# A change to a kernel

A Trainium2 kernel in raw Bass. Each change is traced through the code before it is run; then its result is given, and at the end why.

## The inputs

From the reference program:

~~~python
kernel_name = 'mk_cond_seq_d4_seqx_r8_79cba3'
~~~

The reference program's inputs, by name, type and shape:

~~~text
x: float32 [32, 128, 144]
cond_1152: float32 [32, 144]
L0_cond_P: float32 [144, 64]
L0_cond_W: float32 [2016, 144]
L0_cond_b: float32 [2016]
L1_cond_qkv_w: float32 [144, 432]
L1_cond_qkv_b: float32 [432]
L1_cond_proj_w: float32 [144, 144]
L1_cond_proj_b: float32 [144]
L1_cond_fc1_w: float32 [144, 576]
L1_cond_fc1_b: float32 [576]
L1_cond_fc2_w: float32 [576, 144]
L1_cond_fc2_b: float32 [144]
L1_cond_ada_w: float32 [144, 864]
L1_cond_ada_b: float32 [864]
L2_cond_g1: float32 [1]
L2_cond_g2: float32 [1]
L2_cond_qkv_w: float32 [432, 144]
L2_cond_qkv_b: float32 [432]
L2_cond_qg: float32 [1]
L2_cond_kg: float32 [1]
L2_cond_proj_w: float32 [144, 144]
L2_cond_proj_b: float32 [144]
L2_cond_fc1_w: float32 [576, 144]
L2_cond_fc1_b: float32 [576]
L2_cond_fc2_w: float32 [144, 576]
L2_cond_fc2_b: float32 [144]
L2_cond_ada_w: float32 [864, 144]
L2_cond_ada_b: float32 [864]
L3_cond_w_adaln: float32 [144, 864]
L3_cond_b_adaln: float32 [864]
L3_cond_w_qkv: float32 [144, 432]
L3_cond_b_qkv: float32 [432]
L3_cond_w_proj: float32 [144, 144]
L3_cond_b_proj: float32 [144]
L3_cond_w_gate: float32 [144, 4]
L3_cond_w1: float32 [4, 144, 576]
L3_cond_b1: float32 [4, 576]
L3_cond_w2: float32 [4, 576, 144]
L3_cond_b2: float32 [4, 144]
~~~

## The kernel

This version passes the check below. Parts that the changes do not touch are left out, as marked.

~~~python
from contextlib import ExitStack
import numpy as np
import concourse.bass as bass
from concourse import mybir
F32 = mybir.dt.float32
BF16 = mybir.dt.bfloat16
ACT = mybir.ActivationFunctionType
ALU = mybir.AluOpType
AX = mybir.AxisListType
P = 128
B = 32
T = 128
D = 144
DT = D - P
H = 16
DH = D // H
HID = 4 * D
MT = 5
HL = HID - 4 * P
R = 64
E = 4
L = 3
G = 4
PAIRS = B // 2
SLOT = 64
# ... lines 26 to 37 stand in the diff
    with ctx:
        def sb(name, shape, dt=F32):
            return ctx.enter_context(nc.sbuf_tensor(name, shape, dt))
        def sem(name):
            return ctx.enter_context(nc.semaphore(name))
        bank = [ctx.enter_context(nc.psum_tensor(f"bank{i}", [P, 512], F32)) for i in range(8)]
        x_all = sb("x_all", [P, B, D])
        gate_all = sb("gate_all", [P, 2, B, D])
        ident = sb("ident", [P, P])
        identb = sb("identb", [P, P], BF16)
        w_main = [sb(f"w_main{l}", [P, MAIN_W[l]]) for l in range(L)]
        w_tail = [sb(f"w_tail{l}", [DT + 1, TAIL_W[l]]) for l in range(L)]
        w_last = [sb(f"w_last{l}", [HL + 1, LAST_W[l]]) for l in range(L)]
        mod = sb("mod", [P, L, 4, B])
        modt = sb("modt", [DT, L, 4, B])
        mean_all = sb("mean_all", [P, B])
        rstd_all = sb("rstd_all", [P, B])
        var_all = sb("var_all", [P, B])
        stats = sb("stats", [P, 2, 6])
        aggr = sb("aggr", [P, 2, 2])
        mhalf = sb("mhalf", [P, 1])
# ... lines 59 to 62 left out
        w_in = [sem(f"w_in{l}") for l in range(L)]
        ones_ready = sem("ones_ready")
# ... lines 65 to 515 left out
        def variance(dve, rms, both, b, done, ms, count):
            if rms:
                nc.vector.scalar_tensor_tensor(out=both[:, 1:2], in0=both[:, 0:1], scalar=both[:, 0:1], in1=both[:, 1:2], op0=ALU.mult, op1=ALU.add).then_inc(ms, 1)
                dve.wait_ge(ms, count + 1)
                nc.vector.tensor_scalar(var_all[:, bass.ds(b, 1)], both[:, 1:2], 1e-24 / D, None, ALU.max).then_inc(done, 1)
            else:
                nc.vector.tensor_copy(mean_all[:, bass.ds(b, 1)], both[:, 0:1])
                nc.vector.tensor_scalar(var_all[:, bass.ds(b, 1)], both[:, 1:2], 1e-6, None, ALU.add).then_inc(done, 1)
        with ExitStack() as c:
# ... lines 525 to 559 left out
            with nc.Block() as block:
# ... lines 561 to 567 left out
                            nc.tensor.transpose(b_tp[0:DT, T:2 * T], hn[:, w, P:D], ident[:, :]).then_inc(S["ht_mm"], 1)
# ... lines 569 to 585 left out
                            nc.tensor.matmul(b_mm[:, 0:3 * D], ht1[:, w, :], w_tail[0][:, 0:3 * D], start=False, stop=True).then_inc(S["qkv_mm"], 1)
# ... lines 587 to 591 left out
                            nc.tensor.matmul(b_pj[:, 0:D], at1[:, u, :], w_tail[0][:, 3 * D:4 * D], start=False, stop=True).then_inc(S["proj_mm"], 1)
# ... lines 593 to 596 left out
                    def step(b, u, front=True, middle=True, sums=True, last=True):
                        w = 1 - u
                        if middle:
                            act.wait_ge(S["sub_done"], b + 1)
                            nc.scalar.activation(prob[:, u, :, :], score[:, u, :, :], ACT.Exp, scale=SM).then_inc(S["exp_done"], 1)
                        if front:
                            act.wait_ge(S["qkv_mm"], b + 2)
                            nc.scalar.copy(qkv[:, w, :], b_mm[:, 0:3 * D]).then_inc(S["qkv_done"], 1)
                        if last:
                            act.wait_ge(S["y_mm"], b - 1)
                            nc.scalar.copy(at0[:, u, :], b_ty[:, 0:T]).then_inc(S["y_done"], 1)
                            nc.scalar.copy(at1[0:DT, u, :], b_ty[0:DT, T:2 * T]).then_inc(S["y_done"], 1)
# ... lines 609 to 611 left out
                    def step(b, u, front=True, middle=True, sums=True, last=True):
                        w = 1 - u
                        if middle:
                            pool.wait_ge(S["exp_done"], b + 1)
                            if sums and last:
                                pool.wait_ge(S["pvsum_mm"], b - 1)
                            nc.gpsimd.tensor_tensor(pv_prod[:, u, :, :, :], prob[:, u, :, :].rearrange("p h k -> p k h").unsqueeze(3).to_broadcast([P, H, H, DH]),
                                                    qkv[:, u, 2 * D:3 * D].rearrange("p (k d) -> p k d", d=DH).unsqueeze(2).to_broadcast([P, H, H, DH]), ALU.mult).then_inc(S["pv_done"], 1)
                        if last:
                            pool.wait_ge(S["var_new"], b - 1)
                            nc.gpsimd.tensor_tensor(rstd_all[:, bass.ds(b - 2, 1)], var_all[:, bass.ds(b - 2, 1)], mhalf[:, :], ALU.pow).then_inc(S["rstd_new"], 1)
# ... lines 623 to 626 left out
                    def step(b, u, front=True, middle=True, sums=True, last=True):
                        if not sums:
                            return
                        w = 1 - u
                        sp.wait_ge(S["out_done"], b)
                        sp.dma_start(turned[b - 1].rearrange("h t d -> t h d"), out_h[:, w, :].rearrange("p (h d) -> p h d", d=DH)).then_inc(S["turn_out"], 16)
                        sp.wait_ge(S["turn_out"], b * 16)
                        sp.dma_start(y[:, w, :], turned[b - 1].rearrange("h t d -> (h t d)").rearrange("(p q) -> p q", q=D)).then_inc(S["turn_in"], 16)
                    drive(nc.sync, step)
                @block.vector
                def _(dve):
                    def step(b, u, front=True, middle=True, sums=True, last=True):
# ... lines 639 to 641 left out
                            nc.vector.tensor_scalar(hn[:, w, :], x_all[:, nb, :], mean_all[:, bass.ds(nb, 1)], rstd_all[:, bass.ds(nb, 1)], ALU.subtract, ALU.mult).then_inc(S["hn_done"], 1)
                        if middle:
                            dve.wait_ge(S["qkv_done"], b + 1)
                            heads = qkv[:, u, :].rearrange("p (s h d) -> p s h d", s=3, d=DH)
# ... lines 646 to 649 left out
                            nc.vector.tensor_scalar(ht0[:, w, :], b_tp[:, 0:T], mod[:, 0, 1, bass.ds(nb, 1)], mod[:, 0, 0, bass.ds(nb, 1)], ALU.mult, ALU.add).then_inc(S["ht_done"], 1)
                            nc.vector.tensor_scalar(ht1[0:DT, w, :], b_tp[0:DT, T:2 * T], modt[:, 0, 1, bass.ds(nb, 1)], modt[:, 0, 0, bass.ds(nb, 1)], ALU.mult, ALU.add).then_inc(S["ht_done"], 1)
# ... lines 652 to 668 left out
                            nc.vector.tensor_tensor(upd[:, u, :], b_pj[:, 0:D], gate_all[:, 0, pb, :], ALU.mult).then_inc(S["upd_done"], 1)
                            dve.wait_ge(S["upd_done"], b - 1)
                            nc.vector.tensor_tensor(x_all[:, pb, :], x_all[:, pb, :], upd[:, u, :], ALU.add).then_inc(S["x_new"], 1)
# ... lines 672 to 684 left out
                    nc.vector.memset(ht1[:, :, :], 1.0).then_inc(S["set"], 1)
                    nc.vector.memset(at1[:, :, :], 1.0).then_inc(S["set"], 1)
                    dve.wait_ge(S["set"], 2)
                    drive(nc.vector, step)
                    dve.wait_ge(S["var_new"], B)
                    dve.wait_ge(S["rsum_done"], B)
        if stop == 4:
            with nc.Block() as block:
                @block.sync
                def _(sp):
                    sp.dma_start(t["out"].rearrange("b t d -> t b d"), x_all[:, :, :]).then_inc(consts_in, 16)
                    sp.dma_start(t["dbg"][0:P, 0:B], mean_all[:, :]).then_inc(consts_in, 16)
                    sp.dma_start(t["dbg"][0:P, B:2 * B], rstd_all[:, :]).then_inc(consts_in, 16)
# ... lines 698 to 701 left out
        hn = sb("hn", [P, 2, D])
        ht0 = sb("ht0", [P, 2, T])
        ht1 = sb("ht1", [DT + 1, 2, T])
        qkvs = sb("qkvs", [P, 2, 3 * D])
        sq = sb("sq", [P, 2 * D])
        ssum = sb("ssum", [P, 2 * H])
        rq = sb("rq", [P, 2 * H])
        gq = sb("gq", [P, 2 * H])
        qk = sb("qk", [P, 2 * D])
        rest = sb("rest", [P, 2 * D])
        stack = sb("stack", [P, 2, H, SLOT], BF16)
# ... lines 713 to 741 stand in the diff
                for s in range(2):
                    nc.vector.tensor_scalar(gq[:, s * H:(s + 1) * H], gain[:, 2 + s:3 + s].to_broadcast([P, H]), DH ** 0.5, None, ALU.mult).then_inc(S["set_done"], 1)
                for c in range(2):
                    r = slice(SLOT * c, SLOT * c + H)
                    nc.vector.tensor_tensor(pick[r, :, :], ident[r, SLOT * c:SLOT * c + H:2].unsqueeze(2).to_broadcast([H, H // 2, T]),
                                            ident[r, SLOT * c + 1:SLOT * c + H:2].unsqueeze(2).to_broadcast([H, H // 2, T]), ALU.add).then_inc(S["set_done"], 1)
                dve.wait_ge(S["set_done"], 9)
                nc.vector.memset(va[:, :, :, DH:DH + 1], 1.0).then_inc(S["set_done"], 1)
                dve.wait_ge(S["set_done"], 10)
                for l in range(L):
                    dve.wait_ge(w_in[l], 48)
# ... lines 753 to 780 stand in the diff
                            for half in range(2):
                                if D_:
                                    pe.wait_ge(S["exp_done"], n * 4 - 2 + 2 * half)
                                for h in range(8 * half, 8 * half + 8):
                                    r = slice(SLOT * (h % 2), SLOT * (h % 2) + PIECES * DH)
                                    mm = nc.tensor.matmul(bank_hs[half][h % 2][:, (h % 8) // 2 * T:((h % 8) // 2 + 1) * T], qs[r, u, h // 2, :], ks[r, u, h // 2, :],
# ... lines 787 to 811 stand in the diff
                                pe.wait_ge(S["ks_done"], n + 1)
# ... lines 813 to 841 stand in the diff
                                pe.wait_ge(S["max_done"], 2 * n + 1 + half)
                                for h in range(8 * half, 8 * half + 8):
                                    r = SLOT * (h % 2)
                                    dst = bank_hs[half][h % 2][:, (h % 8) // 2 * T:((h % 8) // 2 + 1) * T]
# ... lines 846 to 860 stand in the diff
                            act.wait_ge(S["qkv_done"], n + 2)
                            src = qkvs[:, w, 0:2 * D]
                            if rms:
                                act.wait_ge(S["qkn_done"], n + 2)
                                src = qk[:, :]
                            src = src.rearrange("p (s h d) -> p s h d", s=2, d=DH)
                            for s in range(2):
# ... lines 868 to 896 stand in the diff
                            pieces = stack[:, :, :, 0:PIECES * DH].rearrange("p s h (c d) -> p s h c d", d=DH)
                            less = rest[:, :].rearrange("p (s h d) -> p s h d", s=2, d=DH)
                            pool.wait_ge(S["midp_done"], 2 * n + 4)
                            for s in range(2):
                                nc.gpsimd.tensor_tensor(pieces[:, s, :, 5 * s, :], less[:, s], pieces[:, s, :, 4, :], ALU.subtract).then_inc(S["low_done"], 1)
                        if A and rms:
                            pool.wait_ge(S["ssum_done"], 2 * n + 6)
# ... lines 904 to 917 stand in the diff
                            dve.wait_ge(S["s_mm"], 2 * n + 1 + half)
# ... lines 919 to 929 stand in the diff
                            if rms:
                                nc.vector.tensor_scalar(hn[:, u, :], x_all[:, b + 2, :], rstd_all[:, bass.ds(b + 2, 1)], gain[:, 0:1], ALU.mult, ALU.mult).then_inc(S["hn_done"], 1)
                            else:
                                nc.vector.tensor_scalar(hn[:, u, :], x_all[:, b + 2, :], mean_all[:, bass.ds(b + 2, 1)], rstd_all[:, bass.ds(b + 2, 1)], ALU.subtract, ALU.mult).then_inc(S["hn_done"], 1)
                        if B_ and rms:
# ... lines 935 to 953 stand in the diff
                            high, low = neg[:, :, 0:H:2], neg[:, :, 1:H:2]
                            nc.vector.tensor_scalar(high, top, -1.0, None, ALU.mult).then_inc(S["neg_done"], 1)
# ... lines 956 to 988 stand in the diff
            experts = E if l == 2 else 1
# ... lines 990 to 997 stand in the diff
                def tsb(name, shape, dt=F32):
                    return c.enter_context(nc.sbuf_tensor(f"m{l}_{name}", shape, dt))
                hn = tsb("hn", [P, G, D])
                h0 = tsb("h0", [P, 2, G * T])
                h1 = tsb("h1", [DT + 1, 2, G * T])
                hid = tsb("hid", [P, 2, MT, G * T])
                upd = tsb("upd", [P, G, D])
                st = tsb("st", [P, G, 6])
                ag = tsb("ag", [P, G, 2])
                lg = tsb("lg", [P, G, E])
                cmp = tsb("cmp", [P, G, E, E])
                cmp2 = tsb("cmp2", [P, G, E, E])
# ... lines 1010 to 1016 left out
                S = {k: sem(f"m{l}_" + k) for k in names}
                b_h0, b_h1, b_lg = bank[0], bank[1], bank[1]
# ... lines 1019 to 1027 left out
                def width(m):
                    return P if m < MT - 1 else HL
                with nc.Block() as block:
                    @block.tensor
                    def _(pe):
                        def step(g, u, front=True, products=True):
                            w = 1 - u
                            def fc1(e):
                                for m in range(MT):
                                    t_done = (g * experts + e) * MT + m
                                    if not isinstance(g, int) or t_done >= 4:
# ... lines 1039 to 1048 stand in the diff
                                    pe.wait_ge(S["upd_done"], (g * experts + e) * 2 + WARM2)
                                for s in range(G):
                                    for m in range(MT):
                                        k = P if m < MT - 1 else HL + 1
                                        wt = w_main[l][:, off2 + (e * 4 + m) * D:off2 + (e * 4 + m + 1) * D] if m < MT - 1 else w_last[l][:, e * D:(e + 1) * D]
                                        mm = nc.tensor.matmul(b_fc2[s // 2][:, (s % 2) * D:(s % 2 + 1) * D], hid[0:k, e % 2 if experts > 1 else u, m, s * T:(s + 1) * T], wt,
                                                              start=(m == 0), stop=(m == MT - 1))
                                    if s % 2:
                                        mm.then_inc(S["fc2_mm"], 1)
                            if products:
                                pe.wait_ge(S["h_done"], g * 2 * G + 2 * G)
                                fc1(0)
# ... lines 1061 to 1063 left out
                            if front:
                                pe.wait_ge(S["hn_done"], g * G + 2 * G)
                                for s in range(G):
                                    nc.tensor.transpose(b_h0[:, s * T:(s + 1) * T], hn[:, s, 0:P], ident[:, :])
                                for s in range(G):
                                    if s == 0 and l == 2 and products:
                                        pe.wait_ge(S["lg_done"], g + 1)
                                    mm = nc.tensor.transpose(b_h1[0:DT, s * T:(s + 1) * T], hn[:, s, P:D], ident[:, :])
                                mm.then_inc(S["h_mm"], 1)
                            if products:
                                fc2(experts - 1)
                            if front and l == 2:
                                pe.wait_ge(S["set"], 2)
# ... lines 1077 to 1083 stand in the diff
                            return (u * experts * MT + e * MT + m) % 4 if (2 * experts * MT) % 4 == 0 else (u * 2 + m) % 4
                        def b_fc1_of(j):
                            return b_fc1[j]
                        drive(nc.tensor, step)
                    @block.scalar
                    def _(act):
                        def step(g, u, front=True, products=True):
                            w = 1 - u
                            if products:
                                for e in range(experts):
                                    for m in range(MT):
                                        tile = (g * experts + e) * MT + m
                                        j = (u * experts * MT + e * MT + m) % 4 if (2 * experts * MT) % 4 == 0 else (u * 2 + m) % 4
                                        if m == 0:
                                            if experts > 1 and (not isinstance(g, int) or g * experts + e >= 2):
                                                act.wait_ge(S["set"], 2)
                                                act.wait_ge(S["fc2_mm"], (g * experts + e) * 2 - 2)
                                            elif experts == 1 and (not isinstance(g, int) or g >= 1):
                                                act.wait_ge(S["fc2_mm"], g * 2)
                                        act.wait_ge(S["fc1_mm"], tile + 1)
                                        nc.scalar.activation(hid[0:width(m), e % 2 if experts > 1 else u, m, :], b_fc1[j][0:width(m), :], gelu).then_inc(S["gelu_done"], 1)
                            if front and l == 2:
                                act.wait_ge(S["route"], g + 2)
                                nc.scalar.activation(wts[:, w, :, :], lg[:, :, :], ACT.Exp).then_inc(S["exp_done"], 1)
                        drive(nc.scalar, step)
                    @block.gpsimd
                    def _(pool):
                        def step(g, u, front=True, products=True):
                            if products:
                                pool.wait_ge(S["var_new"], g * G + G)
                                nc.gpsimd.tensor_tensor(rstd_all[:, bass.ds(g * G, G)], var_all[:, bass.ds(g * G, G)], mhalf[:, :].to_broadcast([P, G]), ALU.pow).then_inc(S["rstd_new"], 1)
# ... lines 1115 to 1118 left out
                    def _(sp):
# ... lines 1120 to 1122 left out
                            def step(g, u, front=True, products=True):
                                if products:
                                    sp.wait_ge(S["x_new"], g + 1)
                                    sp.dma_start(t["out"][bass.ds(g * G, G)].rearrange("b t d -> t b d"), x_all[:, bass.ds(g * G, G), :]).then_inc(S["stored"], 16)
# ... lines 1127 to 1129 left out
                    def _(dve):
                        def step(g, u, front=True, products=True):
# ... lines 1132 to 1138 left out
                                        nc.vector.tensor_scalar(hn[:, s, :], x_all[:, q, :], rstd_all[:, bass.ds(q, 1)], gain[:, 1:2], ALU.mult, ALU.mult).then_inc(S["hn_done"], 1)
                                    else:
                                        nc.vector.tensor_scalar(hn[:, s, :], x_all[:, q, :], mean_all[:, bass.ds(q, 1)], rstd_all[:, bass.ds(q, 1)], ALU.subtract, ALU.mult).then_inc(S["hn_done"], 1)
                            def take(e):
                                for half in range(2):
# ... lines 1144 to 1148 left out
                                    for s in range(2 * half, 2 * half + 2):
                                        src = b_fc2[half][:, (s % 2) * D:(s % 2 + 1) * D]
                                        if e == 0:
                                            if s == 0:
                                                dve.wait_ge(S["wts_done"], g + 1)
                                            mm = nc.vector.tensor_scalar(upd[:, s, :], src, wts[:, u, s, e:e + 1], None, ALU.mult)
# ... lines 1155 to 1177 left out
                                nc.vector.tensor_tensor(xs, xs, upd[:, :, :], ALU.add).then_inc(S["x_new"], 1)
# ... lines 1179 to 1233 left out
        def store_all(extra):
            with nc.Block() as block:
                @block.sync
                def _(sp):
# ... lines 1238 to 1257 left out
def lay_out(x):
    def wb(w, b):
        return np.concatenate([w, b[None]], 0)
    def fc2(w, b):
        main = w[:4 * P].reshape(4, P, D).transpose(1, 0, 2).reshape(P, 4 * D)
# ... lines 1263 to 1271 left out
    a["sign"] = np.concatenate([sign, sign], 0)
    a["ident"] = np.eye(P, dtype=np.float32)
    a["gains"] = np.concatenate([x["L2_cond_g1"], x["L2_cond_g2"], x["L2_cond_qg"], x["L2_cond_kg"]])
    a["ada"] = np.stack([wb(x["L1_cond_ada_w"], x["L1_cond_ada_b"]), wb(x["L2_cond_ada_w"].T, x["L2_cond_ada_b"]),
                         wb(x["L3_cond_w_adaln"], x["L3_cond_b_adaln"])])
    for l, (qkv, proj, fc1, f2) in enumerate((
        (wb(x["L1_cond_qkv_w"], x["L1_cond_qkv_b"]), wb(x["L1_cond_proj_w"], x["L1_cond_proj_b"]),
         [wb(x["L1_cond_fc1_w"], x["L1_cond_fc1_b"])], [fc2(x["L1_cond_fc2_w"], x["L1_cond_fc2_b"])]),
        (wb(x["L2_cond_qkv_w"].T, x["L2_cond_qkv_b"]), wb(x["L2_cond_proj_w"].T, x["L2_cond_proj_b"]),
         [wb(x["L2_cond_fc1_w"].T, x["L2_cond_fc1_b"])], [fc2(x["L2_cond_fc2_w"].T, x["L2_cond_fc2_b"])]),
        (wb(x["L3_cond_w_qkv"], x["L3_cond_b_qkv"]), wb(x["L3_cond_w_proj"], x["L3_cond_b_proj"]),
# ... lines 1283 to 1297 stand in the diff
    import concourse.bacc as bacc
    from concourse.bass_utils import run_bass_kernel_spmd
    nc = bacc.Bacc("TRN2", target_bir_lowering=False, num_devices=1)
    arrays = lay_out({k: np.asarray(v) for k, v in inputs.items()})
# ... lines 1302 to 1306 left out
~~~

## The check

Each version is built for the chip and then run in the instruction-level simulator with its race detector on. The run must end, and the outputs must be finite and agree with the reference within bounds. A version can fail by a data race, a semaphore race, a deadlock, NaN or inf, wrong values, a read of memory that it has not written, or a refusal by the build. The simulator fills memory that was never written with NaN and refuses most reads of bytes that still belong to an earlier tile. The race detector takes semaphore waits and drains, with what follows from them, as order. Queue order serves between TensorE's matmuls and transposes, except in the row-tile case below; on another engine it does not order a compute instruction's write after an earlier compute instruction's read, whatever the distance. It also counts as data races, when nothing orders them, two engines on one PSUM bank and 32-partition quadrant, reads included; two matmuls from different row tiles of one tiling mode into one bank and quadrant; and two Pool instructions in which different Q7 cores both read or both write the same 16 partitions, the cores being counted from each operand's start partition. A wait on an engine's compute instruction covers its earlier compute instructions. Most reads of SBUF or PSUM bytes last written under another tensor's name are refused, padding included.

## Change 1, to the kernel above

~~~diff
--- before.py
+++ after.py
@@ -26,12 +26,10 @@
 PIECES = 6
 DOUBLINGS = 10
 SM = DH ** -0.5
-PROJ_W = [D, 4 * D, 4 * D]
-PROJ_TAIL_W = [D, 0, 0]
 EXPERTS = [1, 1, E]
 GATE_W = [0, 0, E]
-MAIN_W = [3 * D + PROJ_W[l] + GATE_W[l] + EXPERTS[l] * (HID + 4 * D) for l in range(L)]
-TAIL_W = [3 * D + PROJ_TAIL_W[l] + GATE_W[l] + EXPERTS[l] * HID for l in range(L)]
+MAIN_W = [3 * D + D + GATE_W[l] + EXPERTS[l] * (HID + 4 * D) for l in range(L)]
+TAIL_W = [3 * D + D + GATE_W[l] + EXPERTS[l] * HID for l in range(L)]
 LAST_W = [D, D, E * D]
 def program(nc, t, stop=99):
     ctx = ExitStack()
@@ -713,29 +711,30 @@
         qs = sb("qs", [P, 2, H // 2, T], BF16)
         ks = sb("ks", [P, 2, H // 2, T], BF16)
         va = sb("va", [P, 2, H, 32])
-        ones = sb("ones", [P, 32])
         rmax = sb("rmax", [P, H])
         neg = sb("neg", [P, 2, SLOT], BF16)
         negt = sb("negt", [P, T], BF16)
         pick = sb("pick", [P, H // 2, T], BF16)
         pt = sb("pt", [P, 2, H, T])
-        recip = sb("recip", [P, 2, 2 * T])
         ot = sb("ot", [P, 4, T])
+        rsum = sb("rsum", [P, H])
+        at = sb("at", [P, 2, D])
+        at0 = sb("at0", [P, T])
+        at1 = sb("at1", [DT + 1, T])
         upd = sb("upd", [P, 2, D])
         names = ("hn_done ht_mm ht_done qkv_mm qkv_done square_done ssum_done rq_done qkn_done high_done va_done rest_done "
                  "midp_done low_done qs_mm qs_done ks_mm ks_done s_mm max_done neg_done negt_mm negt_done st_mm exp_done "
-                 "pv_mm recip_done ot_done proj_mm upd_done x_new stat_done aggr_done var_new rstd_new ms_done set_done").split()
+                 "pv_mm ot_done back_mm rsum_done at_done at_mm at_ev proj_mm upd_done x_new stat_done aggr_done var_new rstd_new ms_done set_done").split()
         S = {k: sem("a_" + k) for k in names}
         bank_hs = [bank[0:2], bank[2:4]]
-        b_t, b_mm, b_tp, b_pj = bank[4], bank[5], bank[6], bank[7]
-        b_pv = [b_pj, b_mm]
+        b_t, b_mm, b_tp, b_ov = bank[4], bank[5], bank[6], bank[7]
         tp16 = b_tp[:, :].bitcast(BF16).rearrange("p (c t) -> p c t", t=T)
         t16 = b_t[:, :].bitcast(BF16)
         with nc.Block() as block:
             @block.vector
             def _(dve):
                 nc.vector.memset(ht1[:, :, :], 1.0).then_inc(S["set_done"], 1)
-                nc.vector.memset(ones[:, :], 1.0).then_inc(S["set_done"], 1)
+                nc.vector.memset(at1[:, :], 1.0).then_inc(S["set_done"], 1)
                 nc.vector.memset(va[:, :, :, :], 0.0).then_inc(S["set_done"], 1)
                 nc.vector.memset(stack[:, :, :, :], 0.0).then_inc(S["set_done"], 1)
                 nc.vector.memset(neg[:, :, :], 0.0).then_inc(S["set_done"], 1)
@@ -753,28 +752,55 @@
         def attention(l):
             base = (l - 1) * B
             wq0, wq1 = w_main[l][:, 0:3 * D], w_tail[l][:, 0:3 * D]
-            wp = w_main[l][:, 3 * D:7 * D].rearrange("p (g d) -> p g d", d=D)
+            wp0, wp1 = w_main[l][:, 3 * D:4 * D], w_tail[l][:, 3 * D:4 * D]
             rms = l == 1
             def drive(eng, step):
-                step(-2, 0, B_=False, C=False, D_=False)
-                step(-1, 1, C=False, D_=False)
-                step(0, 0, D_=False)
-                step(1, 1)
-                with eng.Fori(0, (B - 4) // 2) as i:
-                    step(i * 2 + 2, 0)
-                    step(i * 2 + 3, 1)
+                step(-2, 0, B_=False, C=False, D_=False, F=False)
+                step(-1, 1, C=False, D_=False, F=False)
+                step(0, 0, D_=False, F=False)
+                step(1, 1, F=False)
+                step(2, 0)
+                step(3, 1)
+                with eng.Fori(0, (B - 6) // 2) as i:
+                    step(i * 2 + 4, 0)
+                    step(i * 2 + 5, 1)
                 step(B - 2, 0, A=False)
                 step(B - 1, 1, A=False, B_=False)
                 step(B, 0, A=False, B_=False, C=False)
+                step(B + 1, 1, A=False, B_=False, C=False, D_=False)
             with nc.Block() as block:
                 @block.sync
                 def _(sp):
                     load_gates(sp, 2 * l + 1)
                 @block.tensor
                 def _(pe):
-                    def step(b, u, A=True, B_=True, C=True, D_=True):
+                    def step(b, u, A=True, B_=True, C=True, D_=True, F=True):
                         n = b + base
                         w = 1 - u
+                        if A:
+                            pe.wait_ge(S["hn_done"], n + 3)
+                            if D_:
+                                pe.wait_ge(S["negt_done"], n)
+                            nc.tensor.transpose(b_t[:, 0:T], hn[:, u, 0:P], ident[:, :])
+                            nc.tensor.transpose(b_t[0:DT, T:2 * T], hn[:, u, P:D], ident[:, :]).then_inc(S["ht_mm"], 1)
+                        if D_:
+                            pe.wait_ge(S["va_done"], n)
+                            if F:
+                                pe.wait_ge(S["at_done"], n - 1)
+                            for h in range(H):
+                                if h % 8 == 0:
+                                    pe.wait_ge(S["exp_done"], n * 4 - 2 + h // 4)
+                                r = 32 * (h % 4)
+                                mm = nc.tensor.matmul(b_ov[r:r + 32, h // 4 * T:(h // 4 + 1) * T], va[:, w, h, :], pt[:, w, h, :], start=True, stop=True)
+                            mm.then_inc(S["pv_mm"], 1)
+                        if F:
+                            pe.wait_ge(S["at_done"], n - 1)
+                            if A:
+                                pe.wait_ge(S["ht_done"], 2 * n + 6)
+                            elif D_:
+                                pe.wait_ge(S["negt_done"], n)
+                            nc.tensor.transpose(b_t[:, 0:T], at[:, u, 0:P], ident[:, :])
+                            nc.tensor.transpose(b_t[0:DT, T:2 * T], at[:, u, P:D], ident[:, :]).then_inc(S["at_mm"], 1)
                         if C:
                             pe.wait_ge(S["qs_done"], n + 1)
                             pe.wait_ge(S["ks_done"], n + 1)
@@ -787,25 +813,34 @@
                                                           start=True, stop=True)
                                 mm.then_inc(S["s_mm"], 1)
                         if A:
-                            pe.wait_ge(S["hn_done"], n + 3)
-                            if D_:
-                                pe.wait_ge(S["negt_done"], n)
-                            nc.tensor.transpose(b_t[:, 0:T], hn[:, u, 0:P], ident[:, :])
-                            nc.tensor.transpose(b_t[0:DT, T:2 * T], hn[:, u, P:D], ident[:, :]).then_inc(S["ht_mm"], 1)
+                            pe.wait_ge(S["ht_done"], 2 * n + 6)
+                            if F:
+                                if not (isinstance(b, int) and b < 3):
+                                    pe.wait_ge(S["upd_done"], n - 2)
+                            elif B_:
+                                pe.wait_ge(S["qkv_done"], n + 2)
+                            nc.tensor.matmul(b_mm[:, 0:3 * D], ht0[:, u, :], wq0, start=True, stop=False)
+                            nc.tensor.matmul(b_mm[:, 0:3 * D], ht1[:, u, :], wq1, start=False, stop=True).then_inc(S["qkv_mm"], 1)
                         if D_:
-                            pe.wait_ge(S["va_done"], n)
-                            pe.wait_ge(S["exp_done"], n * 4)
-                            for half in range(2):
-                                if half == 0 and not (isinstance(b, int) and b < 2):
-                                    pe.wait_ge(S["upd_done"], n - 1)
-                                if half == 1 and B_:
-                                    pe.wait_ge(S["qkv_done"], n + 2)
-                                for h in range(8 * half, 8 * half + 8):
-                                    r = 32 * (h % 4)
-                                    c = (h % 8) // 4 * T
-                                    nc.tensor.matmul(b_pv[half][r:r + 32, c:c + T], va[:, w, h, :], pt[:, w, h, :], start=True, stop=True)
-                                    mm = nc.tensor.matmul(b_pv[half][r:r + 32, 2 * T + c:3 * T + c], ones[:, :], pt[:, w, h, :], start=True, stop=True)
-                                mm.then_inc(S["pv_mm"], 1)
+                            pe.wait_ge(S["ot_done"], n)
+                            for g in range(4):
+                                mm = nc.tensor.transpose(b_ov[:, g * T:(g + 1) * T], ot[:, g, :], ident[:, :])
+                            mm.then_inc(S["back_mm"], 1)
+                        if F:
+                            pe.wait_ge(S["at_ev"], 2 * n - 2)
+                            if A:
+                                pe.wait_ge(S["qkv_done"], n + 3)
+                            else:
+                                pe.wait_ge(S["upd_done"], n - 2)
+                            nc.tensor.matmul(b_mm[:, 0:D], at0[:, :], wp0, start=True, stop=False)
+                            nc.tensor.matmul(b_mm[:, 0:D], at1[:, :], wp1, start=False, stop=True).then_inc(S["proj_mm"], 1)
+                        if C:
+                            pe.wait_ge(S["neg_done"], 2 * n + 2)
+                            if F:
+                                pe.wait_ge(S["at_ev"], 2 * n - 2)
+                            elif A:
+                                pe.wait_ge(S["ht_done"], 2 * n + 6)
+                            nc.tensor.transpose(t16[:, 0:T], neg[:, :, :].rearrange("p c s -> p (c s)"), identb[:, :]).then_inc(S["negt_mm"], 1)
                         if B_:
                             pe.wait_ge(S["low_done"], 2 * n + 4)
                             if C:
@@ -813,29 +848,6 @@
                             for c in range(8):
                                 mm = nc.tensor.transpose(tp16[:, c, :], stack[:, 0, 2 * c:2 * c + 2, :].rearrange("p h s -> p (h s)"), identb[:, :])
                             mm.then_inc(S["qs_mm"], 1)
-                        if C:
-                            pe.wait_ge(S["neg_done"], 2 * n + 2)
-                            if A:
-                                pe.wait_ge(S["ht_done"], 2 * n + 6)
-                            nc.tensor.transpose(t16[:, 0:T], neg[:, :, :].rearrange("p c s -> p (c s)"), identb[:, :]).then_inc(S["negt_mm"], 1)
-                        if A:
-                            pe.wait_ge(S["ht_done"], 2 * n + 6)
-                            if D_:
-                                pe.wait_ge(S["ot_done"], 2 * n)
-                            elif B_:
-                                pe.wait_ge(S["qkv_done"], n + 2)
-                            nc.tensor.matmul(b_mm[:, 0:3 * D], ht0[:, u, :], wq0, start=True, stop=False)
-                            nc.tensor.matmul(b_mm[:, 0:3 * D], ht1[:, u, :], wq1, start=False, stop=True).then_inc(S["qkv_mm"], 1)
-                        if D_:
-                            pe.wait_ge(S["ot_done"], 2 * n)
-                            for g in range(4):
-                                mm = nc.tensor.matmul(b_pj[:, 0:D], ot[:, g, :], wp[:, g, :], start=(g == 0), stop=(g == 3))
-                            mm.then_inc(S["proj_mm"], 1)
-                        if B_:
-                            pe.wait_ge(S["qs_done"], n + 2)
-                            for c in range(8):
-                                mm = nc.tensor.transpose(tp16[:, c, :], stack[:, 1, 2 * c:2 * c + 2, :].rearrange("p h s -> p (h s)"), identb[:, :])
-                            mm.then_inc(S["ks_mm"], 1)
                         if C:
                             pe.wait_ge(S["negt_done"], n + 1)
                             for half in range(2):
@@ -846,15 +858,20 @@
                                     nc.tensor.matmul(dst, ks[r:r + PIECES * DH, u, h // 2, :], qs[r:r + PIECES * DH, u, h // 2, :], start=True, stop=False)
                                     mm = nc.tensor.matmul(dst, pick[r:r + H, h // 2, :], negt[r:r + H, :], start=False, stop=True)
                                 mm.then_inc(S["st_mm"], 1)
+                        if B_:
+                            pe.wait_ge(S["qs_done"], n + 2)
+                            for c in range(8):
+                                mm = nc.tensor.transpose(tp16[:, c, :], stack[:, 1, 2 * c:2 * c + 2, :].rearrange("p h s -> p (h s)"), identb[:, :])
+                            mm.then_inc(S["ks_mm"], 1)
                     drive(nc.tensor, step)
                 @block.scalar
                 def _(act):
-                    def step(b, u, A=True, B_=True, C=True, D_=True):
+                    def step(b, u, A=True, B_=True, C=True, D_=True, F=True):
                         n = b + base
                         w = 1 - u
                         if C:
                             if not (isinstance(b, int) and b < 2):
-                                act.wait_ge(S["pv_mm"], 2 * n - 2)
+                                act.wait_ge(S["pv_mm"], n - 1)
                             act.wait_ge(S["qkv_done"], n + 1)
                             nc.scalar.copy(va[:, u, :, 0:DH], qkvs[:, u, 2 * D:3 * D].rearrange("p (h d) -> p h d", d=DH)).then_inc(S["va_done"], 1)
                         if B_:
@@ -868,29 +885,37 @@
                                 dst = stack[:, s, :, 0:PIECES * DH].rearrange("p h (c d) -> p h c d", d=DH)
                                 dst = dst[:, :, 1::2, :] if s == 0 else dst[:, :, 0:3, :]
                                 nc.scalar.copy(dst, src[:, s].unsqueeze(2).to_broadcast([P, H, 3, DH])).then_inc(S["high_done"], 1)
+                        if D_:
+                            act.wait_ge(S["pv_mm"], n)
+                            nc.scalar.copy(ot[:, :, :].rearrange("p g t -> p (g t)"), b_ov[:, :]).then_inc(S["ot_done"], 1)
+                        if B_:
                             act.wait_ge(S["rest_done"], n + 2)
                             less = rest[:, :].rearrange("p (s h d) -> p s h d", s=2, d=DH)
                             for s in range(2):
                                 dst = stack[:, s, :, 0:PIECES * DH].rearrange("p h (c d) -> p h c d", d=DH)
                                 dst = dst[:, :, 2::2, :] if s == 0 else dst[:, :, 3:5, :]
                                 nc.scalar.copy(dst, less[:, s].unsqueeze(2).to_broadcast([P, H, 2, DH])).then_inc(S["midp_done"], 1)
+                        if F:
+                            act.wait_ge(S["at_mm"], n - 1)
+                            nc.scalar.copy(at0[:, :], b_t[:, 0:T]).then_inc(S["at_ev"], 1)
+                            nc.scalar.copy(at1[0:DT, :], b_t[0:DT, T:2 * T]).then_inc(S["at_ev"], 1)
                         if A:
                             act.wait_ge(S["qkv_mm"], n + 3)
                             nc.scalar.copy(qkvs[:, u, :], b_mm[:, 0:3 * D]).then_inc(S["qkv_done"], 1)
                             if rms:
                                 act.wait_ge(S["qkv_done"], n + 3)
                                 nc.scalar.activation(sq[:, :], qkvs[:, u, 0:2 * D], ACT.Square).then_inc(S["square_done"], 1)
-                        if B_:
-                            act.wait_ge(S["ks_mm"], n + 2)
-                            nc.scalar.copy(ks[:, w, :, :], tp16).then_inc(S["ks_done"], 1)
                         if C:
                             for c in range(4):
                                 act.wait_ge(S["st_mm"], 2 * n + 1 + c // 2)
                                 nc.scalar.activation(pt[:, u, 8 * (c // 2) + c % 2:8 * (c // 2) + 8:2, :], bank[c][:, :].rearrange("p (h t) -> p h t", t=T), ACT.Exp, scale=SM).then_inc(S["exp_done"], 1)
+                        if B_:
+                            act.wait_ge(S["ks_mm"], n + 2)
+                            nc.scalar.copy(ks[:, w, :, :], tp16).then_inc(S["ks_done"], 1)
                     drive(nc.scalar, step)
                 @block.gpsimd
                 def _(pool):
-                    def step(b, u, A=True, B_=True, C=True, D_=True):
+                    def step(b, u, A=True, B_=True, C=True, D_=True, F=True):
                         n = b + base
                         w = 1 - u
                         if B_:
@@ -904,14 +929,14 @@
                             nc.gpsimd.tensor_tensor(ssum[:, :], ssum[:, :], mhalf[:, :].to_broadcast([P, 2 * H]), ALU.pow).then_inc(S["rq_done"], 1)
                             pool.wait_ge(S["rq_done"], 2 * n + 5)
                             nc.gpsimd.tensor_tensor(rq[:, :], ssum[:, :], gq[:, :], ALU.mult).then_inc(S["rq_done"], 1)
-                        if D_:
-                            pool.wait_ge(S["var_new"], n)
-                            nc.gpsimd.tensor_tensor(rstd_all[:, bass.ds(b - 1, 1)], var_all[:, bass.ds(b - 1, 1)], mhalf[:, :], ALU.pow).then_inc(S["rstd_new"], 1)
+                        if F:
+                            pool.wait_ge(S["var_new"], n - 1)
+                            nc.gpsimd.tensor_tensor(rstd_all[:, bass.ds(b - 2, 1)], var_all[:, bass.ds(b - 2, 1)], mhalf[:, :], ALU.pow).then_inc(S["rstd_new"], 1)
                     drive(nc.gpsimd, step)
                     pool.wait_ge(S["rstd_new"], base + B)
                 @block.vector
                 def _(dve):
-                    def step(b, u, A=True, B_=True, C=True, D_=True):
+                    def step(b, u, A=True, B_=True, C=True, D_=True, F=True):
                         n = b + base
                         w = 1 - u
                         def row_max(half):
@@ -919,11 +944,6 @@
                             for c in range(2):
                                 mm = nc.vector.tensor_reduce(rmax[:, 8 * half + c:8 * half + 8:2], bank_hs[half][c][:, :].rearrange("p (h t) -> p h t", t=T), AX.X, ALU.max)
                             mm.then_inc(S["max_done"], 1)
-                        def over_sums(half):
-                            dve.wait_ge(S["pv_mm"], 2 * n - 1 + half)
-                            nc.vector.reciprocal(recip[:, half, :], b_pv[half][:, 2 * T:4 * T]).then_inc(S["recip_done"], 1)
-                            dve.wait_ge(S["recip_done"], 2 * n - 1 + half)
-                            nc.vector.tensor_tensor(ot[:, 2 * half:2 * half + 2, :].rearrange("p g t -> p (g t)"), b_pv[half][:, 0:2 * T], recip[:, half, :], ALU.mult).then_inc(S["ot_done"], 1)
                         if A:
                             if not (isinstance(b, int) and b < 0):
                                 dve.wait_ge(S["ht_mm"], n + 1)
@@ -935,19 +955,18 @@
                             dve.wait_ge(S["rq_done"], 2 * n + 4)
                             nc.vector.tensor_tensor(qk[:, :].rearrange("p (g d) -> p g d", d=DH), qkvs[:, w, 0:2 * D].rearrange("p (g d) -> p g d", d=DH),
                                                     rq[:, :].unsqueeze(2).to_broadcast([P, 2 * H, DH]), ALU.mult).then_inc(S["qkn_done"], 1)
-                        if C:
-                            row_max(0)
+                        if A:
+                            dve.wait_ge(S["ht_mm"], n + 3)
+                            nc.vector.tensor_scalar(ht0[:, u, :], b_t[:, 0:T], mod[:, l, 1, bass.ds(b + 2, 1)], mod[:, l, 0, bass.ds(b + 2, 1)], ALU.mult, ALU.add).then_inc(S["ht_done"], 1)
+                            nc.vector.tensor_scalar(ht1[0:DT, u, :], b_t[0:DT, T:2 * T], modt[:, l, 1, bass.ds(b + 2, 1)], modt[:, l, 0, bass.ds(b + 2, 1)], ALU.mult, ALU.add).then_inc(S["ht_done"], 1)
                         if B_:
                             dve.wait_ge(S["high_done"], 2 * n + 4)
                             src = qk[:, :] if rms else qkvs[:, w, 0:2 * D]
                             pieces = stack[:, :, :, 0:PIECES * DH].rearrange("p s h (c d) -> p s h c d", d=DH)
                             nc.vector.tensor_tensor(rest[:, :].rearrange("p (s h d) -> p s h d", s=2, d=DH), src.rearrange("p (s h d) -> p s h d", s=2, d=DH),
                                                     pieces[:, :, :, 1, :], ALU.subtract).then_inc(S["rest_done"], 1)
-                        if A:
-                            dve.wait_ge(S["ht_mm"], n + 3)
-                            nc.vector.tensor_scalar(ht0[:, u, :], b_t[:, 0:T], mod[:, l, 1, bass.ds(b + 2, 1)], mod[:, l, 0, bass.ds(b + 2, 1)], ALU.mult, ALU.add).then_inc(S["ht_done"], 1)
-                            nc.vector.tensor_scalar(ht1[0:DT, u, :], b_t[0:DT, T:2 * T], modt[:, l, 1, bass.ds(b + 2, 1)], modt[:, l, 0, bass.ds(b + 2, 1)], ALU.mult, ALU.add).then_inc(S["ht_done"], 1)
                         if C:
+                            row_max(0)
                             row_max(1)
                             dve.wait_ge(S["max_done"], 2 * n + 2)
                             top = rmax[:, :].rearrange("p (j c) -> p c j", c=2)
@@ -956,33 +975,35 @@
                             dve.wait_ge(S["neg_done"], 2 * n + 1)
                             nc.vector.scalar_tensor_tensor(out=low, in0=top, scalar=-1.0, in1=high, op0=ALU.mult, op1=ALU.subtract).then_inc(S["neg_done"], 1)
                         if D_:
-                            over_sums(0)
+                            heads = b_ov[:, :].rearrange("p (h s) -> p h s", s=32)
+                            dve.wait_ge(S["back_mm"], n)
+                            nc.vector.reciprocal(rsum[:, :], heads[:, :, DH]).then_inc(S["rsum_done"], 1)
+                            dve.wait_ge(S["rsum_done"], n)
+                            nc.vector.tensor_tensor(at[:, w, :].rearrange("p (h d) -> p h d", d=DH), heads[:, :, 0:DH], rsum[:, :].unsqueeze(2).to_broadcast([P, H, DH]), ALU.mult).then_inc(S["at_done"], 1)
                         if C:
                             dve.wait_ge(S["negt_mm"], n + 1)
                             nc.vector.tensor_copy(negt[:, :], t16[:, 0:T]).then_inc(S["negt_done"], 1)
-                        if D_:
-                            over_sums(1)
-                        if B_:
-                            dve.wait_ge(S["qs_mm"], n + 2)
-                            nc.vector.tensor_copy(qs[:, w, :, :], tp16).then_inc(S["qs_done"], 1)
-                        if D_:
-                            dve.wait_ge(S["proj_mm"], n)
-                            nc.vector.tensor_tensor(upd[:, w, :], b_pj[:, 0:D], gate_all[:, 0, b - 1, :], ALU.mult).then_inc(S["upd_done"], 1)
-                            dve.wait_ge(S["upd_done"], n)
-                            nc.vector.tensor_tensor(x_all[:, b - 1, :], x_all[:, b - 1, :], upd[:, w, :], ALU.add).then_inc(S["x_new"], 1)
-                            dve.wait_ge(ones_ready, 1)
-                            dve.wait_ge(S["x_new"], n)
-                            nc.vector.bn_stats(stats[:, w, :], x_all[:, b - 1, :]).then_inc(S["stat_done"], 1)
-                            dve.wait_ge(ones_ready, 1)
-                            dve.wait_ge(S["stat_done"], n)
-                            nc.vector.bn_aggr(aggr[:, w, :], stats[:, w, :]).then_inc(S["aggr_done"], 1)
-                            dve.wait_ge(S["aggr_done"], n)
-                            variance(dve, rms, aggr[:, w], b - 1, S["var_new"], S["ms_done"], b - 1)
                         if A and rms:
                             dve.wait_ge(S["square_done"], n + 3)
                             nc.vector.tensor_reduce(ssum[:, :], sq[:, :].rearrange("p (g d) -> p g d", d=DH), AX.X, ALU.add).then_inc(S["ssum_done"], 1)
                             dve.wait_ge(S["ssum_done"], 2 * n + 5)
                             nc.vector.tensor_scalar(ssum[:, :], ssum[:, :], 1e-24, None, ALU.max).then_inc(S["ssum_done"], 1)
+                        if B_:
+                            dve.wait_ge(S["qs_mm"], n + 2)
+                            nc.vector.tensor_copy(qs[:, w, :, :], tp16).then_inc(S["qs_done"], 1)
+                        if F:
+                            dve.wait_ge(S["proj_mm"], n - 1)
+                            nc.vector.tensor_tensor(upd[:, u, :], b_mm[:, 0:D], gate_all[:, 0, b - 2, :], ALU.mult).then_inc(S["upd_done"], 1)
+                            dve.wait_ge(S["upd_done"], n - 1)
+                            nc.vector.tensor_tensor(x_all[:, b - 2, :], x_all[:, b - 2, :], upd[:, u, :], ALU.add).then_inc(S["x_new"], 1)
+                            dve.wait_ge(ones_ready, 1)
+                            dve.wait_ge(S["x_new"], n - 1)
+                            nc.vector.bn_stats(stats[:, u, :], x_all[:, b - 2, :]).then_inc(S["stat_done"], 1)
+                            dve.wait_ge(ones_ready, 1)
+                            dve.wait_ge(S["stat_done"], n - 1)
+                            nc.vector.bn_aggr(aggr[:, u, :], stats[:, u, :]).then_inc(S["aggr_done"], 1)
+                            dve.wait_ge(S["aggr_done"], n - 1)
+                            variance(dve, rms, aggr[:, u], b - 2, S["var_new"], S["ms_done"], b - 2)
                     drive(nc.vector, step)
                     dve.wait_ge(S["var_new"], base + B)
         def mlp(l):
@@ -990,8 +1011,7 @@
             phase = 2 * l + 1
             rms = l == 1
             gelu = ACT.Gelu if l == 0 else ACT.Gelu_apprx_tanh
-            off = 3 * D + PROJ_W[l] + GATE_W[l]
-            offt = 3 * D + PROJ_TAIL_W[l] + GATE_W[l]
+            off = 3 * D + D + GATE_W[l]
             off2 = off + experts * HID
             groups = B // G
             with ExitStack() as c:
@@ -1039,10 +1059,9 @@
                                         pe.wait_ge(S["set"], 2)
                                         pe.wait_ge(S["gelu_done"], t_done - 3 + WARM)
                                     o = off + e * HID + m * P
-                                    ot = offt + e * HID + m * P
                                     dst = b_fc1_of(t_done_mod(g, u, e, m))[0:width(m), :]
                                     nc.tensor.matmul(dst, w_main[l][:, o:o + width(m)], h0[:, u, :], start=True, stop=False)
-                                    nc.tensor.matmul(dst, w_tail[l][:, ot:ot + width(m)], h1[:, u, :], start=False, stop=True).then_inc(S["fc1_mm"], 1)
+                                    nc.tensor.matmul(dst, w_tail[l][:, o:o + width(m)], h1[:, u, :], start=False, stop=True).then_inc(S["fc1_mm"], 1)
                             def fc2(e):
                                 pe.wait_ge(S["gelu_done"], (g * experts + e + 1) * MT + WARM)
                                 if not isinstance(g, int) or g or e:
@@ -1077,7 +1096,7 @@
                                 pe.wait_ge(S["h_done"], g * 2 * G + 4 * G)
                                 for s in range(G):
                                     nc.tensor.matmul(b_lg[:, s * E:(s + 1) * E], h0[:, w, s * T:(s + 1) * T], w_main[2][:, off - E:off], start=True, stop=False)
-                                    mm = nc.tensor.matmul(b_lg[:, s * E:(s + 1) * E], h1[:, w, s * T:(s + 1) * T], w_tail[2][:, offt - E:offt], start=False, stop=True)
+                                    mm = nc.tensor.matmul(b_lg[:, s * E:(s + 1) * E], h1[:, w, s * T:(s + 1) * T], w_tail[2][:, off - E:off], start=False, stop=True)
                                 mm.then_inc(S["lg_mm"], 1)
                         WARM = WARM2 = 0
                         def t_done_mod(g, u, e, m):
@@ -1283,15 +1302,9 @@
          [wb(x["L3_cond_w_gate"], np.zeros(E, np.float32))] + [wb(x["L3_cond_w1"][e], x["L3_cond_b1"][e]) for e in range(E)],
          [fc2(x["L3_cond_w2"][e], x["L3_cond_b2"][e]) for e in range(E)]),
     )):
-        if l == 0:
-            proj_main, proj_tail = proj[:P], proj[P:]
-        else:
-            spread = np.zeros((4, 32, 4, D), np.float32)
-            spread[:, :DH] = proj[:D].reshape(4, 4, DH, D).transpose(1, 2, 0, 3)
-            spread[0, DH, 0] = proj[D]
-            proj_main, proj_tail = spread.reshape(P, 4 * D), proj[P:, :0]
-        a[f"main{l}"] = np.concatenate([qkv[:P], proj_main] + [w[:P] for w in fc1] + [m for m, _ in f2], 1)
-        a[f"tail{l}"] = np.concatenate([qkv[P:], proj_tail] + [w[P:] for w in fc1], 1)
+        first = np.concatenate([qkv, proj] + fc1, 1)
+        a[f"main{l}"] = np.concatenate([first[:P]] + [m for m, _ in f2], 1)
+        a[f"tail{l}"] = first[P:]
         a[f"last{l}"] = np.concatenate([m for _, m in f2], 1)
     return {k: np.ascontiguousarray(v) for k, v in a.items()}
 def kernel(**inputs):
~~~

### Trace

1. Hunks in order.
 - Constants: `MAIN_W` and `TAIL_W` now hold D projection columns for every layer.
 - Allocation: `ones`, `recip` leave; `rsum`, `at`, `at0`, `at1` enter. Semaphore `recip_done` leaves; `back_mm rsum_done at_done at_mm at_ev` enter. Bank 7 becomes `b_ov`, bank 5 also takes the projection, and the `ones` memset becomes an `at1` memset.
 - `drive`: new stage F, steps -2..B+1.
 - PE: new order, PV to bank 7, transposes back, `at` transposes into bank 4, projection into bank 5.
 - ACT: `ot`, `at0`, `at1` copies; `ks` copy moved last; `pv_mm` rate halved.
 - Pool: rstd moves to F.
 - DVE: `rsum`, `at`, F tail, reordering.
 - MLP: `offt` becomes `off`.
 - `lay_out`: plain projection rows.

2. Weights. `first` is `[qkv, proj] + fc1` with D + 1 rows, so main gets 128 and tail 17. Columns 3D:4D are the projection in both, gates end at `off`, and fc1 follows. `wp0`, `wp1` and `off` match these. Main rows shrink by 3456 bytes over two layers while tails grow by 1152; the new buffers total 2240 against 2176 removed. Space falls.

3. Initial writes. `set_done` still reaches 9 and then 10, with one memset exchanged for another. Row DT of `at1` is 1.0 under its own name; ACT writes only `at1[0:DT]`, in a later block. The bias row is sound.

4. Layout. PV puts head h on rows 32*(h%4)+j and columns (h//4)*T. All 128 by 512 words of bank 7 are written, since four column quadrants times four column ranges are covered, so the full `ot` copy reads nothing unwritten. The back transpose of group g gives column 128g+32(h%4)+j = 32h+j, which is what `"p (h s) -> p h s", s=32` reads. Column DH of `va` is 1, so `heads[:, :, DH]` is the row sum. The product gives `at` in h*DH+d order, as the plain projection rows need. `heads` is the only PSUM tensor input of that DVE instruction, which the Trainium skill permits (at most one). Each PV matmul starts afresh, so cleared written-bits in bank 7 hurt no open group.

5. Counts. For step b, n = b+base. D_ starts at b=1: `pv_mm`, `ot_done`, `back_mm`, `at_done` end step b at n. F starts at b=2: `at_mm`, `proj_mm`, `upd_done` end at n-1 and `at_ev` at 2n-2. The loop runs b=4..29, then 30..33. F runs 2..33, which is 32 trips, so the final `var_new` of base+B is met. D_ runs 1..32. `ms_done` with count b-2 starts at 0. Counts agree.

6. Bank 7. PV at step b waits `at_done` n-1, which covers both DVE reads of step b-1. ACT copies after `pv_mm` n; the back transposes wait `ot_done` n; DVE waits `back_mm` n. At b=1 the block boundary stands before. PV waits `exp_done` 4n-2 for heads 0..7 and 4n for 8..15, matching the order of the exps. Ordered throughout.

7. Bank 4. The hn transposes at step b follow `negt_done` n, the last read of step b-1. At transposes: with A, `ht_done` 2n+6 closes the DVE reads. For b=30..32, `negt_done` n does so. At b=33 there is neither: the last access is the `at` pair of step 32, and PE passed `at_ev` 2*(base+32)-2 before that step's projection. The negt transpose waits `at_ev` 2n-2, or `ht_done` at b=0,1. No open collision.

8. Bank 5. qkv at step b with F waits `upd_done` n-2, the projection read of step b-1. At b=2 `isinstance(b, int) and b < 3` skips it, and the `elif` on `qkv_done` is skipped as well. Does qkv of step 2 overwrite a bank that ACT still copies from step 1? In step 1 ACT makes the qkv copy before its four exps. PE in step 2 has already waited `exp_done` 4n during PV, and a wait on an engine's compute instruction covers its earlier compute instructions. Closed. At b=3 the wait is base+1, met by F of step 2. The projection waits `qkv_done` n+3 with A, or `upd_done` n-2 at 30..33, which F of the previous step supplies.

9. Single buffers.
 - `ot`: ACT rewrites after `pv_mm` n, which follows the back transposes of step b-1 on PE.
 - `at0`/`at1`: rewritten after `at_mm` n-1, which follows the projection of step b-1.
 - `rsum`: DVE rewrites it after reading it in step b-1. DVE queue order does not count, but `back_mm` n follows PE's wait on `at_done` n-1. Ordered.
 - `at[:, w]`: PE's reads two D_ steps on come before `back_mm` n.
 - `upd`, `stats`, `aggr`: DVE waits its own `upd_done` n-1 before `bn_stats`, covering the earlier variance reads, even at b=32 and 33 where B_ no longer runs. The `upd[:, u]` rewrite follows waits on `x_new` in earlier steps.

10. Moved lines.
 - `stack`: ACT's next high copies rely on `ks_mm`. The wait now sits at the end of the step but still before the next high copies.
 - `qkvs[:, u]`: ACT reads it for `va`, then overwrites it. DVE's wait on `high_done` 2n+4 covers the `va` copy, and ACT waits `rest_done` n+2 before the qkv copy. Ordered.
 - `va`, `pt`: `pv_mm` n-1 is the PV of batch b-2, which held the same slot.
 - `ht0[:, u]`: DVE waits `ht_mm` n+3, behind PE's qkv of step b-2.
 - `sq`: ACT waits `qkn_done` n+2, behind DVE's last reduce. `ssum`: `rq_done` 2n+4 precedes DVE's rewrite.
 - `neg` and `negt` rewrites follow `negt_mm`, from this step or the last.

11. Could a cycle form in a middle step? PE's hn transposes feed DVE `ht`, and `ht` needs only `rq_done` of step b-1. PV needs step b-1 values. At transposes need `ht_done`. Scores need `qs_done` and `ks_done` from step b-1. qkv needs an upd from step b-1. ACT: `ot` after high, then midp (DVE `rest`, already free), then `at0` and qkv. Back transposes need `ot`; the projection needs `at_ev` and `qkv_done`, both reached. DVE: row maxima after the scores, then `at` after back, then `negt` after PE's projection, then `ssum` after ACT's square, then `qs`, whose PE half needs Pool's low. PE's st needs `negt_done`; ACT's exps follow; ks needs `qs_done`; F needs `proj_mm`. Every wait points backward. At steps 30..33 the dropped stages drop their waits with them. Step 33: PE needs `at_done` base+32, given at step 32. No cycle.

12. Semaphores. Each new one has a single incrementing engine, so no wait can be met by different engines' increments. The net addition is four semaphores; the total cannot be formed because other lists are left out.

13. Forecast. No fault was found. The riskiest access is the qkv matmul at b=2 over ACT's read of bank 5, closed by `pe.wait_ge(S["exp_done"], n * 4 - 2 + h // 4)`. Next is the `rsum` rewrite, closed by `dve.wait_ge(S["back_mm"], n)`. The values keep the same mathematics in fp32. A pass is forecast.

Verdict before the run: it passes the check (chance of passing: 88 in 100).

### Result

The version passed the check.

## Why change 1 passed

A near version failed with a data race:

~~~text
PsumBankConflict: PSUM bank conflict (core 0): PE WRITE(bank5) and the earlier DVE READ(bank5) both use PSUM bank 5, partitions 0-31, and nothing orders them: the earlier instruction is DVE instruction #2871 and engine PE is only synchronized with DVE instructions through #2870.
Prior Instruction I-7690 : DVE TensorTensor wait:S[a_proj_mm]>=29 out=[dt.float32@upd_set:[[288, 128], [1, 144]]] in=[dt.float32@bank5_set:[[512, 128], [1, 144]], dt.float32@gate_all_set+4032:[[9216, 128], [1, 144]]] op=AluOpType.mult  update:S[a_upd_done]++1
[cut]
~~~

From that version to this one:

~~~diff
--- before.py
+++ after.py
@@ -831,4 +831,6 @@
                             if A:
                                 pe.wait_ge(S["qkv_done"], n + 3)
+                            else:
+                                pe.wait_ge(S["upd_done"], n - 2)
                             nc.tensor.matmul(b_mm[:, 0:D], at0[:, :], wp0, start=True, stop=False)
                             nc.tensor.matmul(b_mm[:, 0:D], at1[:, :], wp1, start=False, stop=True).then_inc(S["proj_mm"], 1)
~~~

Rule: two engines on one PSUM bank and quadrant must be ordered. The check and the message state it, and the Trainium skill's PSUM page makes it a real hardware error.

The weakest place is the tail. The projection now shares `b_mm` (bank 5) with qkv. While A runs, `pe.wait_ge(S["qkv_done"], n + 3)` precedes the projection, and the qkv write before it waits `upd_done` n-2. With A=False both go.

The message's read waits `a_proj_mm` >= 29, so n-1 = 29 and n = 30: DVE's `upd` multiply at step 30, layer 1. The PE write is likely step 31's projection. Step 30 itself is still ordered by a chain: ACT waits `rest_done` n+2 under B_ before the `at_ev` copies, and DVE issues that `rest` after step 29's multiply. B_ is False at step 31. There PE has only `qs_done` 32 from step 30, the copy just before the multiply, which is likely #2870; the multiply is #2871.

The added `pe.wait_ge(S["upd_done"], n - 2)` asks for 29, exactly what that multiply increments to. The earlier kernel, with the projection in `b_pj`, had `upd_done` n-1 before PV's first half.

The trace in hindsight. Step 8 decided it: "The projection waits `qkv_done` n+3 with A, or `upd_done` n-2 at 30..33" names the very line the near version lacks. It did not show that without this line step 30 stays ordered through `rest_done` and the break comes at step 31.

Step 9 is false in "PE's reads two D_ steps on": PE reads that `at` slot one step after it is written; the rewrite comes two steps after. The ordering by `back_mm` n still holds.

Step 13 ranked the b=2 qkv write and `rsum` above this wait. Step 12 left the semaphore total open because lists are left out; the pass settles that the build accepts it, and that step 11's orders end in the simulator.

To carry over. When two products come to share a PSUM bank and the loop is software-pipelined, check each peeled tail step: where a disabled stage takes its wait away, the next write must still be ordered after the last reader, for instance by a chain that remains or by a wait of its own.
